# A change to a kernel

A Trainium2 kernel in raw Bass. Each change is traced through the code before it is run; then its result is given, and at the end why.

## The inputs

From the reference program:

~~~python
kernel_name = 'mk_adaln_ffn_d1_seqx_r4_637a3e'
_drawn_inputs = setup_inputs
def setup_inputs(seed: int=0):
    np.random.seed(seed)
    _w = jnp.asarray
    def _rec_inputs():
        import jax
        import jax.numpy as jnp
        _rk = jax.random.key(seed)
        x = -0.000125 + 0.9999 * jax.random.normal(jax.random.fold_in(_rk, 1), (32, 64, 256), jnp.float32)
        _lenS = 64 - jax.random.randint(jax.random.fold_in(_rk, 7), (32,), 0, max(1, 64 // 4) + 1, jnp.int32)
        _lenS2 = 64 - jax.random.randint(jax.random.fold_in(_rk, 8), (32,), 0, max(1, 64 // 4) + 1, jnp.int32)
        cond_1024 = jax.random.uniform(jax.random.fold_in(_rk, 11), (32, 256), jnp.float32, 0.0, 0.999927)
        return (x, cond_1024)
    x, cond_1024 = _rec_inputs()
    def _L0_cond_setup():
        import jax, jax.numpy as jnp
        import numpy as np
        DT = 0.001
        key = jax.random.key(seed)
        k1, k2 = jax.random.split(key)
        inputs = jax.random.normal(k1, (16, 512, 256), dtype=jnp.float32)
        initial_state = jax.random.uniform(k2, (16, 256), dtype=jnp.float32)
        return {'inputs': inputs, 'initial_state': initial_state}
    _L0_cond_all = _L0_cond_setup()
    _L0_cond_in = {k: v for k, v in _L0_cond_all.items() if k in ()}
    del _L0_cond_all
    def _L0_ffn_setup():
        import jax, jax.numpy as jnp
        import numpy as np
        HID, FFN, E, K = (256, 1024, 8, 2)
        CAP_FACTOR = 1.25
        key = jax.random.key(seed)
        k1, k2, k3, k4 = jax.random.split(key, 4)
        B, T = (4, 512)
        x = jax.random.normal(k1, (B, T, HID), dtype=jnp.float32)
        router_w = jax.random.normal(k2, (E, HID), dtype=jnp.float32) * 0.02
        w1 = jax.random.normal(k3, (E, HID, FFN), dtype=jnp.float32) * 0.02
        w2 = jax.random.normal(k4, (E, FFN, HID), dtype=jnp.float32) * 0.02
        return {'x': x, 'router_w': router_w, 'w1': w1, 'w2': w2}
    _L0_ffn_all = _L0_ffn_setup()
    _L0_ffn_in = {k: v for k, v in _L0_ffn_all.items() if k in ('router_w', 'w1', 'w2')}
    del _L0_ffn_all
    return {'x': x, 'cond_1024': cond_1024, 'L0_ffn_router_w': _L0_ffn_in['router_w'], 'L0_ffn_w1': _L0_ffn_in['w1'], 'L0_ffn_w2': _L0_ffn_in['w2']}
def setup_inputs(seed=0):
    import zlib
    import numpy as np
    out = dict(_drawn_inputs(seed))
    spreads = {}
    factors = {}
    for name, (base, spread) in spreads.items():
        noise = np.random.default_rng([zlib.crc32(name.encode()), seed]).standard_normal(out[name].shape)
        drawn = base * np.exp(spread * noise) if base else spread * noise
        out[name] = jnp.asarray(drawn.astype(out[name].dtype))
    for name, factor in factors.items():
        out[name] = (out[name] * factor).astype(out[name].dtype)
    return out
~~~

## The kernel

This version passes the check below. Parts that the changes do not touch are left out, as marked.

~~~python
from contextlib import ExitStack
import concourse.bass as bass
import numpy as np
from concourse import mybir
F32 = mybir.dt.float32
F32R = mybir.dt.float32r
BF16 = mybir.dt.bfloat16
I32 = mybir.dt.int32
U32 = mybir.dt.uint32
ALU = mybir.AluOpType
ACT = mybir.ActivationFunctionType
AX_X = mybir.AxisListType.X
P = 128
DT = np.float32(0.001)
SPIKE = float(np.float32(1.0) / DT)
TOP_K = 2
CAP_FACTOR = 1.25
HALF_ULP = 2.0 ** -25
RUN_MAX = 0.49
FAR = 4096.0
def adaln_ffn_kernel(nc, x, cond, router_w, w1, w2, out):
    B, T, H = x.shape
    E, _, FFN = w1.shape
    N = B * T
    TILES = N // P
    BPT = P // T
    KC = H // P
    FC = FFN // P
    CH = FC // 2
    CAP = max(1, int(CAP_FACTOR * N / E * TOP_K))
    ST = 2
    SLOTS = ST * P
    PAIRS = P
    HALF = PAIRS // 2
    EVENTS = P
    JM = 8
    D = E // 2
    MI = 3
    LIST = 2 * JM
    FINE = 2.0 ** -17
    X_MAX = RUN_MAX / (T * float(DT)) - 0.05
    WARM_START = 8
    WARM = (4, 4, 4, 6)
    WARM_MID = (3, 6, 3, 3, 2, 3)
    XG = TILES // 2
    SIGN_GROUPS = (1, 3, 5, 6)
    PLAIN_GROUPS = tuple(g for g in range(XG) if g not in SIGN_GROUPS)
    GW = 2 * H
    x_tiles = x.rearrange("(j h) t c -> (h t) j c", h=BPT)
    out_tiles = out.rearrange("(j h) t c -> (h t) j c", h=BPT)
    out_rows = out.rearrange("b t c -> (b t) c")
    x_in_rows = x.rearrange("b t c -> (b t) c")
    w1_rows = w1.rearrange("e h f -> (e h) f")
    with ExitStack() as ctx:
        def sb(name, shape, dt=F32):
            return ctx.enter_context(nc.sbuf_tensor(name, shape, dt))
        def psum(name, shape, dt=F32):
            return ctx.enter_context(nc.psum_tensor(name, shape, dt))
        def sem(name):
            return ctx.enter_context(nc.semaphore(name))
        cum_seq = sb("cum_seq", [P, P])
        cum_tile = sb("cum_tile", [P, P], BF16)
        zone = sb("zone", [P, P + B - 2], BF16)
        zone_half = sb("zone_half", [P, P + B - 2], BF16)
        tri = sb("tri", [2 * B, 2, 2, B])
        head_row = sb("head_row", [1, P], BF16)
        slot_neg = sb("slot_neg", [P, ST])
        channel_row = sb("channel_row", [1, H], BF16)
        fine_row = sb("fine_row", [1, H], BF16)
        middle_row = sb("middle_row", [1, H], BF16)
        list_no = sb("list_no", [2 * B, LIST])
        above = sb("above", [P, 1])
        ones_b = sb("ones_b", [P, P], BF16)
        odd_from = sb("odd_from", [P, 2 * E], BF16)
        ident = sb("ident", [P, P])
        ident_b = sb("ident_b", [P, P], BF16)
        none_b = sb("none_b", [P, E], BF16)
        ident3 = sb("ident3", [3 * B, B], BF16)
        slot1 = sb("slot1", [P, SLOTS], BF16)
        slot_no = sb("slot_no", [P, ST])
        first_two = sb("first_two", [P, TOP_K * E])
        desc = sb("desc", [P, E])
        cond3 = sb("cond3", [3 * B, H])
        theta = sb("theta", [3 * B, H])
        theta_r = sb("theta_r", [3 * B, H])
        theta_mid = sb("theta_mid", [3 * B, H], BF16)
        theta3 = sb("theta3", [3 * B, H], BF16)
        in_range = sb("in_range", [3 * B, H])
        spread = sb("spread", [3 * B, B, T], BF16)
        router_rows = sb("router_rows", [E, H])
        routerT = sb("routerT", [P, KC, E])
        router_s = sb("router_s", [P, KC, E])
        router_r = sb("router_r", [P, KC, E])
        router3 = sb("router3", [P, 3, KC, E], BF16)
        x_sb = sb("x_sb", [P, TILES, H])
        RING = 4
        rate = sb("rate", [P, RING, 2, H])
        spare_sb = sb("spare_sb", [P, TILES, H])
        zero1 = sb("zero1", [P, 1])
        floors = sb("floors", [P, RING, 2, H], BF16)
        cum_r = sb("cum_r", [P, P], F32R)
        x_hi = sb("x_hi", [P, RING, 2, H], F32R)
        x_lo = sb("x_lo", [P, RING, 2, H], F32R)
# ... lines 104 to 150 left out
        PI = 4
# ... lines 152 to 154 left out
        spare_theta = spare_sb[:, :, :].rearrange("p j c -> p (j c)")
        ev_pair = sb("ev_pair", [P, D, PAIRS])
        map_got = sb("map_got", [P, D, MI])
        pair_map = sb("pair_map", [P, ST, E, HALF], BF16)
        w1_index = sb("w1_index", [P, D], I32)
        w1_got = sb("w1_got", [P, D, FFN])
        w2_sb = sb("w2_sb", [P, E, FC, H])
        hT = spare_theta[:, 0:2 * FC * PAIRS].rearrange(
            "p (d f n) -> p d f n", d=2, f=FC)
        y = rate[:, 0, :, :]
        y_hi = sb("y_hi", [PAIRS, 2, H], F32R)
        y_lo = sb("y_lo", [PAIRS, 2, H], F32R)
        pairs = sb("pairs", [PAIRS, D, PI])
        pair_a = sb("pair_a", [PAIRS, D])
        pair_gate = sb("pair_gate", [PAIRS, D])
        to_out = sb("to_out", [PAIRS, D, SLOTS], F32R)
        ffn_out = floors[:, 0:2, :, :].rearrange("p a b c -> p (a b c)").bitcast(F32).rearrange(
            "p (t c) -> p t c", t=ST)
# ... lines 173 to 175 left out
        NV = 1 + 1 + 2 + 2 * ST * E + ST * TOP_K
# ... lines 177 to 202 left out
        GQ = 4
        NQ = TILES // GQ
        V = 28
# ... lines 206 to 210 left out
        g_w2 = w2_flat[:, size:2 * size].rearrange("p (s f c) -> p s f c", s=2, f=FC)
        g_h = w1_got[:, :, :].rearrange("p d f -> p (d f)").rearrange("p (f n) -> p f n", f=FC)
        g_acc = x_sb
        bank = [psum(f"bank{i}", [P, 512]) for i in range(8)]
# ... lines 215 to 232 left out
        zone_set = sem("zone_set")
        x_seen = sem("x_seen")
        cums = sem("cums")
        floored = sem("floored")
        signed = sem("signed")
        weighed = sem("weighed")
        events_set = sem("events_set")
        window_set = sem("window_set")
        positions_set = sem("positions_set")
        levels_set = sem("levels_set")
        offsets = sem("offsets")
        counts_set = sem("counts_set")
        more_set = sem("more_set")
        lists_set = sem("lists_set")
        fetched = sem("fetched")
        fetched_more = sem("fetched_more")
        level_rows = sem("level_rows")
        spiked = sem("spiked")
        spiked2 = sem("spiked2")
        level_set = sem("level_set")
        apart_set = sem("apart_set")
        turned_s = sem("turned_s")
        spikesT_out = sem("spikesT_out")
        spikesT_out2 = sem("spikesT_out2")
        info_set = sem("info_set")
        lead_set = sem("lead_set")
        lead_mats = sem("lead_mats")
        lead_ones_set = sem("lead_ones_set")
        lead_counts = sem("lead_counts")
        far_set = sem("far_set")
        far_in = sem("far_in")
        inactive_set = sem("inactive_set")
        limit_set = sem("limit_set")
        logits = sem("logits")
        shift_set = sem("shift_set")
        exps = sem("exps")
        chose = sem("chose")
        ranked = sem("ranked")
        routes = sem("routes")
        placed = sem("placed")
        placed2 = sem("placed2")
        channels_set = sem("channels_set")
        pairs_set = sem("pairs_set")
        maps_set = sem("maps_set")
        info_set2 = sem("info_set2")
        mapped = sem("mapped")
        map_out = sem("map_out")
        combined = sem("combined")
        out_set = sem("out_set")
        rows_clear = sem("rows_clear")
        index_set = sem("index_set")
        rows_in = sem("rows_in")
        y_ready = sem("y_ready")
        pairs_mapped = sem("pairs_mapped")
        few_in = sem("few_in")
        indexed = sem("indexed")
        pair_mm = sem("pair_mm")
        paired = sem("paired")
        w1_in = [sem(f"w1_in{i}") for i in range(D)]
        h_ready = sem("h_ready")
        h_done = sem("h_done")
        y_set = sem("y_set")
        y_hi_set = sem("y_hi_set")
        y_lo_set = sem("y_lo_set")
        added = sem("added")
        summed_up = sem("summed_up")
        verdict_mm = sem("verdict_mm")
        verdict_set = sem("verdict_set")
        warm_set = sem("warm_set")
        warmed = sem("warmed")
        turned = sem("turned")
        turned_out = sem("turned_out")
        gx_in = sem("gx_in")
        g_vec = sem("g_vec")
        g_rates = sem("g_rates")
        g_cums = sem("g_cums")
        g_xts = sem("g_xts")
        g_logits = sem("g_logits")
        g_max = sem("g_max")
        g_exps = sem("g_exps")
        g_hot = sem("g_hot")
        g_ranks = sem("g_ranks")
        g_routed = sem("g_routed")
        w_in = [sem("w_in0"), sem("w_in1")]
        h_mm = sem("h_mm")
        h_act = sem("h_act")
        y_mm = sem("y_mm")
        y_add = sem("y_add")
        out_done = sem("out_done")
        CUM = [bank[i] for i in (0, 1, 2, 6)]
        q4_ps = bank[3][:, 0:H]
        q_ps = bank[3][0:B, 0:H]
        q_act_ps = bank[3][B:2 * B, 0:H]
        offset_ps = bank[4][0:2 * B, 0:1]
        end_ps = bank[4][0:2 * B, 1:2]
        list_ps = bank[5][:, 64:64 + ST * (2 * LIST + 1)].rearrange("p (t i) -> p t i", t=ST)
        more_ps = bank[7][:, 32:32 + ST * 2 * LIST].rearrange("p (t q i) -> p t q i", t=ST, q=2)
        levels_ps = [bank[k][:, 0:H] for k in (0, 3)]
        turned_ps = [bank[k][:, 0:KC * P].rearrange("p (k s) -> p k s", k=KC) for k in (1, 6)]
        lead_ps = bank[3][:, 0:ST]
        logit_s = bank[7][:, 0:ST * E].rearrange("p (t e) -> p t e", t=ST)
        rank_ps_s = bank[5][:, 0:ST * 2 * E].rearrange("p (t e) -> p t e", t=ST)
        pair_place_ps = bank[4][:, 128:128 + ST * E].rearrange("p (t e) -> p t e", t=ST)
        event_place_ps = bank[5][:, 160:160 + ST * E].rearrange("p (t e) -> p t e", t=ST)
        pair_ps = bank[0][:, 32:32 + PI * D].rearrange("p (d i) -> p d i", d=D)
        verdict_ps = bank[6][0:1, 0:1]
        MAP = [bank[i][:, 0:MI] for i in (0, 1, 6, 7)]
        OUT = [bank[t][:, 0:H] for t in range(ST)]
        HID = [[bank[2], bank[3]], [bank[4], bank[5]]]
        Y = [bank[6][:, 0:H], bank[7][:, 0:H]]
        csum = bank[0][:, 0:KC * P].rearrange("p (k n) -> p k n", k=KC)
        logit = bank[1][:, 0:E]
        rank_ps = bank[2][:, 0:TOP_K * E]
        total_ps = bank[3][:, 0:TOP_K * E]
        def wait_floors(engine, g):
            if g in SIGN_GROUPS:
                engine.wait_ge(signed, SIGN_GROUPS.index(g) + 1)
            else:
                engine.wait_ge(floored, PLAIN_GROUPS.index(g) + 1)
        block = ctx.enter_context(nc.Block())
# ... lines 353 to 383 left out
        def _(pool):
# ... lines 385 to 403 left out
            def numbers(out, pattern, base=0, step=0):
                return g.iota(out, pattern, base=base, channel_multiplier=step,
                              allow_small_or_imprecise_dtypes=True)
            numbers(channel_row[:, :], [[1, H]]).then_inc(consts, 1)
            g.memset(above[:, :], 2.0 ** -60).then_inc(masks, 1)
# ... lines 409 to 458 left out
            def gather(d):
                pool.wait_ge(cleared, d + 1)
                pool.wait_ge(indexed, d + 1)
                g.indirect_dma_start(
                    out=w1_got[:, d, :], out_offset=None, in_=w1_rows[:, :],
                    in_offset=bass.IndirectOffsetOnAxis(ap=w1_index[:, d:d + 1], axis=0),
                    bounds_check=E * H - 1, oob_is_err=False, compute_op=ALU.bypass).then_inc(w1_in[d], 16)
# ... lines 466 to 483 left out
        MASKS = 26
        @block.tensor
        def _(pe):
            def keep_warm(n):
                for _ in range(n):
                    nc.tensor.matmul(bank[2][:, 0:4 * P], ones_b[:, :],
                                     ones_b[:, :].unsqueeze(1).to_broadcast([P, 4, P]), start=True, stop=True)
            def cumulate(g):
                if g >= len(CUM):
                    wait_floors(pe, g - len(CUM))
                pe.wait_ge(cum_r_set, 1)
                pe.wait_ge(rates, g + 1)
                nc.tensor.matmul(CUM[g % 4][:, 0:GW], cum_r[:, :], x_hi[:, g % RING, :, :].rearrange("p j c -> p (j c)"),
                                 start=True, stop=False)
                pe.wait_ge(rests, g + 1)
                nc.tensor.matmul(CUM[g % 4][:, 0:GW], cum_r[:, :], x_lo[:, g % RING, :, :].rearrange("p j c -> p (j c)"),
# ... lines 500 to 507 left out
            def weigh(g):
                wait_floors(pe, g)
                part = zone_half if g in SIGN_GROUPS else zone
                for i in range(2):
                    at = B - 2 - BPT * (2 * g + i)
                    mm = nc.tensor.matmul(q4_ps, part[:, at:at + P], floors[:, g % RING, i, :],
                                          start=False, stop=(g == XG - 1 and i == 1))
                mm.then_inc(weighed, 1)
            pe.wait_ge(ones_set, 1)
# ... lines 517 to 523 left out
            for g in range(XG):
                cumulate(g)
                if g == 0:
                    pe.wait_ge(masks, 8)
                    pe.wait_ge(zone_set, 2 * BPT + 1)
                    nc.tensor.matmul(q4_ps, head_row[:, :], fine_row[:, :], start=True, stop=False)
                    nc.tensor.matmul(q4_ps, ones_b[0:1, :], middle_row[:, :], start=False, stop=False)
                if g:
# ... lines 532 to 535 left out
            pe.wait_ge(events_set, 1)
            for i, at in enumerate((offset_ps, end_ps)):
                nc.tensor.matmul(at, tri[B:2 * B, i, :, :], events[B:2 * B, :], start=True, stop=True).then_inc(offsets, 1)
            keep_warm(WARM_MID[1])
            pe.wait_ge(positions_set, 1)
            pe.wait_ge(lists_set, 1)
            for t in range(ST):
                mm = nc.tensor.matmul(list_ps[:, t, :], batch_of[:, t * P:(t + 1) * P], lists[:, :], start=True, stop=True)
            mm.then_inc(fetched, 1)
            pe.wait_ge(levels_set, 1)
            for t in range(ST):
                nc.tensor.matmul(levels_ps[t], batch_of[B:2 * B, t * P:(t + 1) * P], levels[B:2 * B, :],
                                 start=True, stop=True).then_inc(level_rows, 1)
            pe.wait_ge(more_set, 2)
            for t in range(ST):
                mm = nc.tensor.matmul(more_ps[:, t, :, :], batch_of[0:B, t * P:(t + 1) * P], more_lists[:, :], start=True, stop=True)
            mm.then_inc(fetched_more, 1)
            keep_warm(WARM_MID[2])
            for t in range(ST):
                pe.wait_ge((spiked, spiked2)[t], 1)
                for k in range(KC):
                    mm = nc.tensor.matmul(turned_ps[t][:, k, :], spikes[:, t, k * P:(k + 1) * P], ident_b[:, :], start=True, stop=True)
                mm.then_inc(turned_s, 1)
            pe.wait_ge(info_set, 1)
            nc.tensor.matmul(lead_ps[:, 0:1], cum_tile[:, :], info[:, 0, 1:2], start=True, stop=True)
            nc.tensor.matmul(lead_ps[:, 1:2], cum_tile[:, :], info[:, 1, 1:2], start=True, stop=False)
            nc.tensor.matmul(lead_ps[:, 1:2], ones_b[:, :], info[:, 0, 1:2], start=False, stop=True).then_inc(lead_counts, 1)
            pe.wait_ge(router3_set, 1)
            for t in range(ST):
                pe.wait_ge((spikesT_out, spikesT_out2)[t], 1)
                for i, k in ((i, k) for i in range(3) for k in range(KC)):
                    mm = nc.tensor.matmul(logit_s[:, t, :], spikesT[:, k, t * P:(t + 1) * P], router3[:, i, k, :],
                                          start=(i == 0 and k == 0), stop=(i == 2 and k == KC - 1))
            mm.then_inc(logits, 1)
            keep_warm(WARM_MID[3])
            pe.wait_ge(lead_mats, ST)
            pe.wait_ge(lead_ones_set, 1)
            pe.wait_ge(chose, 1)
            for t in range(ST):
                mm = nc.tensor.matmul(rank_ps_s[:, t, :], lead_cum[:, t, :], chosen[:, t, :], start=True, stop=(t == 0))
                if t:
                    mm = nc.tensor.matmul(rank_ps_s[:, t, :], lead_ones[:, :], chosen[:, 0, :], start=False, stop=True)
            mm.then_inc(ranked, 1)
            keep_warm(WARM_MID[4])
            pe.wait_ge(routes, 1)
            for t in range(ST):
                nc.tensor.matmul(event_place_ps[:, t, :], cum_tile[:, :], routed[:, t, :], start=True, stop=False)
                for u in range(ST):
                    nc.tensor.matmul(event_place_ps[:, t, 1:E:2], ones_b[:, :], routed[:, u, 0:E:2],
                                     start=False, stop=False, skip_group_check=True)
                mm = nc.tensor.matmul(event_place_ps[:, t, :], ones_b[:, :], routed[:, 0, :] if t else none_b[:, :],
                                      start=False, stop=True)
            mm.then_inc(placed, 1)
            for t in range(ST):
                nc.tensor.matmul(pair_place_ps[:, t, :], ones_b[:, :], odd_from[:, 0:E], start=True, stop=False)
                if t:
                    nc.tensor.matmul(pair_place_ps[:, t, :], lead_ones[:, :], routed[:, 0, :], start=False, stop=False)
                mm = nc.tensor.matmul(pair_place_ps[:, t, :], lead_cum[:, t, :], routed[:, t, :], start=False, stop=True)
            mm.then_inc(placed2, 1)
            keep_warm(WARM_MID[5])
            def make_map(d):
                n = 0
                if d == 0:
                    pe.wait_ge(channels_set, 1)
                    pe.wait_ge(pairs_set, 1)
                for e in (2 * d, 2 * d + 1):
                    pe.wait_ge(maps_set, e + 1)
                    for t in range(ST):
                        mm = nc.tensor.matmul(MAP[d], ev_lane[:, t, e, :], ev_info[:, t, e, :],
                                              start=(n == 0), stop=(n == 2 * ST - 1))
                        n += 1
                mm.then_inc(mapped, 1)
            def take_pairs():
                pe.wait_ge(info_set2, 1)
                pe.wait_ge(pairs_mapped, E)
                for d in range(D):
                    for side in range(2):
                        at = slice(side * HALF, (side + 1) * HALF)
                        for t in range(ST):
                            mm = nc.tensor.matmul(pair_ps[at, d, :], pair_map[:, t, 2 * d + side, :], pair_info[:, t, :, 2 * d + side],
                                                  start=(t == 0), stop=(t == ST - 1))
                mm.then_inc(pair_mm, 1)
            def hidden(d):
                pe.wait_ge(w1_in[d], 16)
                pe.wait_ge(map_out, d + 1)
                for half in range(2):
                    if d >= 2:
                        pe.wait_ge(h_done, 2 * (d - 2) + half + 1)
                    for i in range(CH):
                        f = half * CH + i
                        mm = nc.tensor.matmul(HID[d % 2][half][:, i * PAIRS:(i + 1) * PAIRS],
                                              w1_got[:, d, f * P:(f + 1) * P], ev_pair[:, d, :], start=True, stop=True)
                    mm.then_inc(h_ready, 1)
            def project(d):
                pe.wait_ge(map_out, D)
                if d >= 2:
                    pe.wait_ge(y_set, d - 1)
                for f in range(FC):
                    if f % CH == 0:
                        pe.wait_ge(h_done, 2 * d + f // CH + 1)
                    for side in range(2):
                        if f == 0:
                            pe.wait_ge(w2_in[2 * d + side], 16)
                        at = slice(side * HALF, (side + 1) * HALF)
                        mm = nc.tensor.matmul(Y[d % 2][at, :], hT[:, d % 2, f, at], w2_sb[:, 2 * d + side, f, :],
                                              start=(f == 0), stop=(f == FC - 1))
                mm.then_inc(y_ready, 1)
            def combine(d):
                pe.wait_ge(paired, d + 1)
                if d == D - 1:
                    pe.wait_ge(y_set, d + 1)
                    for t in range(ST):
                        nc.tensor.matmul(OUT[t], to_out[:, d, t * P:(t + 1) * P].bitcast(F32), y[:, d % 2, :],
                                         start=False, stop=True).then_inc(combined, 1)
                else:
                    pe.wait_ge(y_hi_set, d + 1)
                    pe.wait_ge(y_lo_set, d + 1)
                    for t in range(ST):
                        nc.tensor.matmul(OUT[t], to_out[:, d, t * P:(t + 1) * P], y_hi[:, d % 2, :], start=(d == 0), stop=False)
                        nc.tensor.matmul(OUT[t], to_out[:, d, t * P:(t + 1) * P], y_lo[:, d % 2, :],
                                         start=False, stop=False).then_inc(combined, 1)
            for d in range(D):
                make_map(d)
                keep_warm(WARM[d])
            hidden(0)
            project(0)
            take_pairs()
            hidden(1)
            hidden(2)
            project(1)
            combine(0)
            hidden(3)
            project(2)
            combine(1)
            project(3)
            combine(2)
            combine(3)
            pe.wait_ge(summed_up, 1)
            nc.tensor.matmul(verdict_ps, fine_sum[:, :], carry_f[:, :], start=True, stop=True).then_inc(verdict_mm, 1)
            pe.wait_ge(verdict_set, 1)
            with pe.If(pe.value_load(verdict[0:1, 0:1]) != P * NV):
                pe.wait_ge(added, 16 * ST)
                pe.sem_inc(y_mm, 1)
                for k in range(KC):
                    mm = nc.tensor.transpose(bank[0][:, k * B:(k + 1) * B], cond3[0:B, k * P:(k + 1) * P], ident[0:B, 0:B])
                mm.then_inc(turned, 1)
                pe.wait_ge(turned_out, 1)
                with pe.Fori(0, TILES) as j:
                    pe.wait_ge(g_rates, j + 2)
                    for k in range(KC):
                        mm = nc.tensor.matmul(csum[:, k, :], g_rate[:, k * P:(k + 1) * P], cum_seq[:, :], start=True, stop=True)
                    mm.then_inc(g_cums, 1)
                    pe.wait_ge(g_xts, j + 1)
                    for k in range(KC):
                        mm = nc.tensor.matmul(logit, g_xt[:, k, :], routerT[:, k, :], start=(k == 0), stop=(k == KC - 1))
                    mm.then_inc(g_logits, 1)
                    pe.wait_ge(g_hot, j + 1)
                    nc.tensor.matmul(rank_ps, cum_tile[:, :], g_oh[:, :], start=True, stop=True)
                    nc.tensor.matmul(total_ps, ones_b[:, :], g_oh[:, :], start=True, stop=True).then_inc(g_ranks, 1)
                pe.wait_ge(g_routed, 1)
                with pe.Fori(0, E // 2) as pair:
                    for side in range(2):
                        with pe.Fori(0, NQ) as q:
                            step = (pair * 2 + side) * NQ + q
                            pe.wait_ge(w_in[side], pair * 32 + 32)
                            for f in range(FC):
                                if f < 2:
                                    pe.wait_ge(h_act, step * FC + 1)
                                else:
                                    pe.wait_ge(h_act, step * FC + f)
                                for k in range(KC):
                                    mm = nc.tensor.matmul(bank[f % 2][:, 0:GQ * P], g_w1[:, side, k, f * P:(f + 1) * P],
                                                          g_XT[:, k, bass.ds(q * (GQ * P), GQ * P)],
                                                          start=(k == 0), stop=(k == KC - 1))
                                mm.then_inc(h_mm, 1)
                            pe.wait_ge(h_act, step * FC + FC + 1)
                            pe.wait_ge(y_add, step * GQ + 1)
                            for s in range(GQ):
                                for f in range(FC):
                                    mm = nc.tensor.matmul(bank[2 + s][:, 0:H], g_h[:, f, s * P:(s + 1) * P], g_w2[:, side, f, :],
                                                          start=(f == 0), stop=(f == FC - 1))
                            mm.then_inc(y_mm, 1)
        @block.scalar
        def _(act):
            for i in range(1, 3):
                act.dma_start(cond3[i * B:(i + 1) * B, :], cond).then_inc(small_in, 16)
            act.dma_start(router_rows[:, :], router_w).then_inc(few_in, 16)
            def clear_got(d):
                nc.scalar.copy(w1_got[:, d, :], zero1[:, 0:1].to_broadcast([P, FFN])).then_inc(cleared, 1)
            act.wait_ge(warm_set, 2)
            clear_got(0)
            act.wait_ge(masks, 5)
            nc.scalar.copy(cum_r[:, :], cum_seq[:, :]).then_inc(cum_r_set, 1)
            def take_rates(g):
                act.wait_ge(x_in[g], 16)
                if g >= RING:
                    act.wait_ge(cums, g - RING + 1)
                nc.scalar.activation(x_hi[:, g % RING, :, :].rearrange("p j c -> p (j c)"),
                                     x_sb[:, 2 * g:2 * g + 2, :].rearrange("p j c -> p (j c)"), ACT.Relu).then_inc(rates, 1)
            def sign_floors(g):
                act.wait_ge(cums, g + 1)
                if g >= RING:
                    act.wait_ge(weighed, g - RING + 1)
                nc.scalar.activation(floors[:, g % RING, :, :].rearrange("p j c -> p (j c)"), CUM[g % 4][:, 0:GW],
                                     ACT.Sign, bias=above[:, 0:1]).then_inc(signed, 1)
            take_rates(0)
            take_rates(1)
            act.wait_ge(theta_rest, 1)
            nc.scalar.copy(theta3[B:2 * B, :], theta_r[B:2 * B, :]).then_inc(theta_set, 1)
            act.wait_ge(masks, 6)
            take_rates(2)
            take_rates(3)
            sign_floors(1)
            take_rates(4)
            take_rates(5)
            sign_floors(3)
            take_rates(6)
            take_rates(7)
            sign_floors(5)
            sign_floors(6)
            nc.scalar.activation(warm[:, 1:2], warm[:, 0:1], ACT.Exp).then_inc(warmed, 1)
            act.wait_ge(weighed, XG)
            nc.scalar.activation(signs[B:2 * B, :], q_act_ps, ACT.Sign,
                                 accum_out=events[B:2 * B, 0:1]).then_inc(events_set, 1)
            nc.scalar.activation(levels[B:2 * B, :], q_act_ps, ACT.Copy, bias=1.0).then_inc(levels_set, 1)
            act.wait_ge(masks, MASKS)
            act.wait_ge(window_set, 1)
            nc.scalar.activation(lists[B:2 * B, LIST:2 * LIST], list_no[B:2 * B, :], ACT.Identity,
                                 bias=offset[B:2 * B, :]).then_inc(positions_set, 1)
            clear_got(1)
            def gelu(d):
                if d >= 2:
                    act.wait_ge(y_ready, d - 1)
                for half in range(2):
                    act.wait_ge(h_ready, 2 * d + half + 1)
                    nc.scalar.activation(hT[:, d % 2, half * CH:(half + 1) * CH, :].rearrange("p f n -> p (f n)"),
                                         HID[d % 2][half][:, 0:CH * PAIRS], ACT.Gelu, scale=SPIKE).then_inc(h_done, 1)
            act.wait_ge(level_rows, ST)
            act.wait_ge(level_set, 1)
            nc.scalar.activation(apart[:, :], levels_ps[1], ACT.Square, scale=-1.0, bias=level[:, 1:2]).then_inc(apart_set, 1)
            act.wait_ge(apart_set, 1)
            nc.scalar.activation(spikes[:, 1, :], apart[:, :], ACT.Relu, scale=-1.0, bias=1.0).then_inc(spiked2, 1)
            act.wait_ge(lead_set, 1)
            nc.scalar.activation(lead_ones[:, :], ones_b[:, :], ACT.Copy, scale=lead[:, 0:1]).then_inc(lead_ones_set, 1)
            act.wait_ge(turned_s, ST)
            nc.scalar.copy(spikesT[:, :, P:2 * P], turned_ps[1]).then_inc(spikesT_out2, 1)
            act.wait_ge(inactive_set, 2)
            for t in range(ST):
                nc.scalar.activation(limit[:, t, :], first_two[:, :], ACT.Identity, scale=inactive[:, t:t + 1],
                                     bias=room_left[:, t:t + 1]).then_inc(limit_set, 1)
            clear_got(2)
            clear_got(3)
            act.wait_ge(shift_set, 1)
            nc.scalar.activation(expo[:, :, :], shifted[:, :, :], ACT.Exp).then_inc(exps, 1)
            act.wait_ge(warmed, 1)
            nc.scalar.activation(warm[:, 2:3], warm[:, 0:1], ACT.Gelu).then_inc(warmed, 1)
            def round_y(d):
                act.wait_ge(y_set, d + 1)
                if d >= 2:
                    act.wait_ge(combined, ST * (d - 1))
                nc.scalar.copy(y_hi[:, d % 2, :], y[:, d % 2, :]).then_inc(y_hi_set, 1)
            def check_x():
                for g in range(XG):
                    act.wait_ge(x_in[g], 16)
                nc.scalar.activation(x_over[:, :, :].rearrange("p j c -> p (j c)"), x_sb[:, :, :].rearrange("p j c -> p (j c)"),
                                     ACT.Relu, bias=x_bound[:, 0:1], accum_out=faults[:, 0:1]).then_inc(x_seen, 1)
            for d in range(D):
                gelu(d)
                if d >= 1:
                    round_y(d - 1)
                if d == 2:
                    check_x()
            act.wait_ge(verdict_set, 1)
            with act.If(act.value_load(verdict[0:1, 0:1]) != P * NV):
                act.wait_ge(added, 16 * ST)
                act.sem_inc(h_act, 1)
                with act.Fori(0, TILES) as j:
                    act.wait_ge(g_max, j + 1)
                    nc.scalar.activation(g_e[:, :], logit, ACT.Exp, bias=g_one[:, 1:2]).then_inc(g_exps, 1)
                with act.Fori(0, E * NQ) as step:
                    for f in range(FC):
                        act.wait_ge(h_mm, step * FC + f + 1)
                        if f == 0:
                            act.wait_ge(y_mm, step + 1)
                        nc.scalar.activation(g_h[:, f, :], bank[f % 2][:, 0:GQ * P], ACT.Gelu).then_inc(h_act, 1)
        @block.vector
        def _(dve):
            v = nc.vector
            steps = [0]
            def link(ins):
                steps[0] += 1
                ins.then_inc(vec, 1)
                dve.wait_ge(vec, steps[0])
            def loose(ins):
                steps[0] += 1
                ins.then_inc(vec, 1)
            v.memset(warm[:, 0:1], 0.0).then_inc(warm_set, 1)
            v.memset(zero1[:, :], 0.0).then_inc(warm_set, 1)
            loose(v.memset(carry_f[:, :], 1.0))
            loose(v.memset(zone[:, :], 0.0))
            loose(v.memset(zone_half[:, :], 0.0))
            loose(v.memset(head_row[:, :], 0.0))
            dve.wait_ge(vec, steps[0])
            for row, col in ((0, B - 2), (T, B - 1)):
                v.memset(zone[row:row + T, col:col + B + 1:B], 1.0).then_inc(zone_set, 1)
                v.memset(zone_half[row:row + T, col:col + B + 1:B], 0.5).then_inc(zone_set, 1)
            v.memset(head_row[:, 0:B], 1.0).then_inc(zone_set, 1)
            loose(v.memset(none_b[:, :], 0.0))
            dve.wait_ge(masks, 3)
            loose(v.tensor_scalar(spread[:, :, :], ident3[:, :].unsqueeze(2).to_broadcast([3 * B, B, T]), SPIKE, None, ALU.mult))
            dve.wait_ge(small_in, 3 * 16)
            link(v.tensor_scalar(theta[:, :], cond3[:, :], -1.0, HALF_ULP, ALU.add, ALU.add))
            link(v.tensor_copy(theta3[:, :], theta[:, :]))
            steps[0] += 1
            v.tensor_tensor(theta_r[:, :], theta[:, :], theta3[:, :], ALU.subtract).then_inc(vec, 1)
            dve.wait_ge(vec, steps[0])
            v.tensor_copy(theta_mid[2 * B:, :], theta_r[2 * B:, :]).then_inc(theta_rest, 1)
            def take_rests(g):
                dve.wait_ge(rates, g + 1)
                if g >= RING:
                    dve.wait_ge(cums, g - RING + 1)
                v.scalar_tensor_tensor(x_lo[:, g % RING, :, :].rearrange("p j c -> p (j c)"),
                                       x_sb[:, 2 * g:2 * g + 2, :].rearrange("p j c -> p (j c)"), 0.0,
                                       x_hi[:, g % RING, :, :].rearrange("p j c -> p (j c)"),
                                       ALU.max, ALU.subtract).then_inc(rests, 1)
            def take_floors(g):
                dve.wait_ge(cums, g + 1)
                if g >= RING:
                    dve.wait_ge(weighed, g - RING + 1)
                v.tensor_scalar(floors[:, g % RING, :, :].rearrange("p j c -> p (j c)"), CUM[g % 4][:, 0:GW],
                                0.0, -0.5, ALU.is_ge, ALU.add).then_inc(floored, 1)
# ... lines 867 to 877 left out
            dve.wait_ge(router_out, 1)
            loose(v.tensor_scalar(router_s[:, :, :], routerT[:, :, :], SPIKE, None, ALU.mult))
            take_rests(5)
            dve.wait_ge(vec, steps[0])
# ... lines 882 to 915 left out
            link(v.tensor_tensor(picked_more[:, :, :, :], more_ps, own[:, :, :].unsqueeze(2).to_broadcast([P, ST, 2, LIST]), ALU.mult))
            with nc.allow_low_precision("one term of a row is not zero, and it has at most eight bits"):
                v.tensor_reduce(info[:, :, :], picked_more[:, :, :, :], AX_X, ALU.add).then_inc(info_set, 1)
            dve.wait_ge(info_set, 1)
# ... lines 920 to 948 left out
            def make_lanes(e):
                for t in range(ST):
                    ins = v.tensor_scalar(ev_lane[:, t, e, :], slot1[:, 0:EVENTS], event_at[:, t, e:e + 1], None, ALU.is_equal)
                ins.then_inc(maps_set, 1)
            def make_index(d):
                dve.wait_ge(mapped, d + 1)
                link(v.tensor_copy(map_got[:, d, :], MAP[d]))
                v.scalar_tensor_tensor(w1_index[:, d:d + 1], map_got[:, d, 0:1], 2 * d * H - 1 + FAR, map_got[:, d, 1:2],
                                       ALU.add, ALU.add).then_inc(indexed, 1)
            def pair_events(d):
                v.tensor_scalar(ev_pair[:, d, :], slot1[:, 0:PAIRS], map_got[:, d, 2:3], None, ALU.is_equal).then_inc(map_out, 1)
            def take_y(d):
                dve.wait_ge(y_ready, d + 1)
                if d >= 2:
                    dve.wait_ge(combined, ST * (d - 1))
                v.tensor_scalar(y[:, d % 2, :], Y[d % 2], pair_gate[:, d:d + 1], None, ALU.mult).then_inc(y_set, 1)
            def rest_y(d):
                dve.wait_ge(y_hi_set, d + 1)
                v.tensor_tensor(y_lo[:, d % 2, :], y[:, d % 2, :], y_hi[:, d % 2, :], ALU.subtract).then_inc(y_lo_set, 1)
# ... lines 968 to 995 left out
            link(v.tensor_tensor(gate2[:, :], expo[:, :, 1], top_inv[:, :], ALU.mult))
            for k, (dst, gate) in enumerate(((gates_a, gate1), (gates_b, gate2))):
                loose(v.tensor_tensor(dst[:, :, :], kept[:, :, k * E:(k + 1) * E],
                                      gate[:, :].unsqueeze(2).to_broadcast([P, ST, E]), ALU.mult))
# ... lines 1000 to 1020 left out
            C = 1
# ... lines 1022 to 1026 left out
            C += 2
            for first, room in ((0, HALF), (1, PAIRS)):
                loose(v.tensor_scalar(faults[:, C:C + ST * D].rearrange("p (t e) -> p t e", t=ST),
                                      places[:, :, first:E:2], -float(room), None, ALU.add))
# ... lines 1031 to 1056 left out
            with dve.If(dve.value_load(verdict[0:1, 0:1]) != P * NV):
# ... lines 1058 to 1062 left out
                def set_up(ins):
                    setup[0] += 1
                    ins.then_inc(turned_out, 1)
                    dve.wait_ge(turned_out, setup[0])
# ... lines 1067 to 1072 left out
                with dve.Fori(0, TILES) as j:
                    done = [0]
                    def link(ins):
                        done[0] += 1
                        ins.then_inc(g_vec, 1)
                        dve.wait_ge(g_vec, j * V + done[0])
# ... lines 1079 to 1093 left out
                    for k in range(KC):
                        link(v.tensor_tensor(spk[:, k * BPT:(k + 1) * BPT, 0], fl[:, k * BPT:(k + 1) * BPT, 0],
                                                     floor_stateT[:, k, bass.ds(j * BPT, BPT)], ALU.subtract))
                    v.tensor_scalar(g_xt[:, :, :], g_sp[:, :, :], SPIKE, None, ALU.mult).then_inc(g_xts, 1)
                    dve.wait_ge(g_xts, j + 1)
                    link(v.tensor_copy(g_XT[:, :, bass.ds(j * P, P)], g_xt[:, :, :]))
# ... lines 1100 to 1136 left out
_INS = ["x", "cond_1024", "L0_ffn_router_w", "L0_ffn_w1", "L0_ffn_w2"]
_OUTS = [((32, 64, 256), "float32")]
def kernel(**inputs):
# ... lines 1140 to 1145 left out
    for name in _INS:
        a = _np.ascontiguousarray(inputs[name])
        arrays[f"in_{name}_dram"] = a
        args.append(nc.dram_tensor(f"in_{name}_dram", a.shape, _mybir.dt.from_np(a.dtype), kind="ExternalInput").ap())
    for i, (shape, dtype) in enumerate(_OUTS):
        dt = _mybir.dt.from_np(_np.dtype(dtype))
        args.append(nc.dram_tensor(f"out_{i}_dram", shape, dt, kind="ExternalOutput").ap())
    adaln_ffn_kernel(nc, *args)
    r = _run(nc, [arrays], core_ids=[0])
    return r.results[0]["out_0_dram"]
~~~

## The check

Each version is built for the chip and then run in the instruction-level simulator with its race detector on. The run must end, and the outputs must be finite and agree with the reference within bounds. A version can fail by a data race, a semaphore race, a deadlock, NaN or inf, wrong values, a read of memory that it has not written, or a refusal by the build. The simulator fills memory that was never written with NaN and refuses most reads of bytes that still belong to an earlier tile.

## Change 1, to the kernel above

~~~diff
--- before.py
+++ after.py
@@ -41,6 +41,7 @@
     X_MAX = RUN_MAX / (T * float(DT)) - 0.05
     WARM_START = 8
     WARM = (4, 4, 4, 6)
+    FIRST_PARTS = (3, 5, 7)
     WARM_MID = (3, 6, 3, 3, 2, 3)
     XG = TILES // 2
     SIGN_GROUPS = (1, 3, 5, 6)
@@ -289,6 +290,8 @@
         pair_mm = sem("pair_mm")
         paired = sem("paired")
         w1_in = [sem(f"w1_in{i}") for i in range(D)]
+        h_first = sem("h_first")
+        h_first_done = sem("h_first_done")
         h_ready = sem("h_ready")
         h_done = sem("h_done")
         y_set = sem("y_set")
@@ -615,24 +618,35 @@
                             mm = nc.tensor.matmul(pair_ps[at, d, :], pair_map[:, t, 2 * d + side, :], pair_info[:, t, :, 2 * d + side],
                                                   start=(t == 0), stop=(t == ST - 1))
                 mm.then_inc(pair_mm, 1)
+            def first_bank(f):
+                n = sum(last < f for last in FIRST_PARTS)
+                i = f - (FIRST_PARTS[n - 1] + 1 if n else 0)
+                return bank[2 + n][:, i * PAIRS:(i + 1) * PAIRS]
             def hidden(d):
                 pe.wait_ge(w1_in[d], 16)
                 pe.wait_ge(map_out, d + 1)
                 for half in range(2):
-                    if d >= 2:
-                        pe.wait_ge(h_done, 2 * (d - 2) + half + 1)
+                    if d == 2:
+                        pe.wait_ge(h_first_done, len(FIRST_PARTS))
+                    elif d > 2:
+                        pe.wait_ge(h_done, 2 * (d - 3) + half + 1)
                     for i in range(CH):
                         f = half * CH + i
-                        mm = nc.tensor.matmul(HID[d % 2][half][:, i * PAIRS:(i + 1) * PAIRS],
-                                              w1_got[:, d, f * P:(f + 1) * P], ev_pair[:, d, :], start=True, stop=True)
-                    mm.then_inc(h_ready, 1)
+                        to = first_bank(f) if d == 0 else HID[d % 2][half][:, i * PAIRS:(i + 1) * PAIRS]
+                        mm = nc.tensor.matmul(to, w1_got[:, d, f * P:(f + 1) * P], ev_pair[:, d, :], start=True, stop=True)
+                        if d == 0 and f in FIRST_PARTS:
+                            mm.then_inc(h_first, 1)
+                    if d:
+                        mm.then_inc(h_ready, 1)
             def project(d):
                 pe.wait_ge(map_out, D)
                 if d >= 2:
                     pe.wait_ge(y_set, d - 1)
                 for f in range(FC):
-                    if f % CH == 0:
-                        pe.wait_ge(h_done, 2 * d + f // CH + 1)
+                    if d == 0:
+                        pe.wait_ge(h_first_done, sum(last < f for last in FIRST_PARTS) + 1)
+                    elif f % CH == 0:
+                        pe.wait_ge(h_done, 2 * (d - 1) + f // CH + 1)
                     for side in range(2):
                         if f == 0:
                             pe.wait_ge(w2_in[2 * d + side], 16)
@@ -763,11 +777,19 @@
             nc.scalar.activation(lists[B:2 * B, LIST:2 * LIST], list_no[B:2 * B, :], ACT.Identity,
                                  bias=offset[B:2 * B, :]).then_inc(positions_set, 1)
             clear_got(1)
+            def first_gelu():
+                at = 0
+                for n, last in enumerate(FIRST_PARTS):
+                    act.wait_ge(h_first, n + 1)
+                    nc.scalar.activation(hT[:, 0, at:last + 1, :].rearrange("p f n -> p (f n)"),
+                                         bank[2 + n][:, 0:(last + 1 - at) * PAIRS],
+                                         ACT.Gelu, scale=SPIKE).then_inc(h_first_done, 1)
+                    at = last + 1
             def gelu(d):
                 if d >= 2:
                     act.wait_ge(y_ready, d - 1)
                 for half in range(2):
-                    act.wait_ge(h_ready, 2 * d + half + 1)
+                    act.wait_ge(h_ready, 2 * (d - 1) + half + 1)
                     nc.scalar.activation(hT[:, d % 2, half * CH:(half + 1) * CH, :].rearrange("p f n -> p (f n)"),
                                          HID[d % 2][half][:, 0:CH * PAIRS], ACT.Gelu, scale=SPIKE).then_inc(h_done, 1)
             act.wait_ge(level_rows, ST)
@@ -799,10 +821,10 @@
                     act.wait_ge(x_in[g], 16)
                 nc.scalar.activation(x_over[:, :, :].rearrange("p j c -> p (j c)"), x_sb[:, :, :].rearrange("p j c -> p (j c)"),
                                      ACT.Relu, bias=x_bound[:, 0:1], accum_out=faults[:, 0:1]).then_inc(x_seen, 1)
-            for d in range(D):
+            first_gelu()
+            for d in range(1, D):
                 gelu(d)
-                if d >= 1:
-                    round_y(d - 1)
+                round_y(d - 1)
                 if d == 2:
                     check_x()
             act.wait_ge(verdict_set, 1)
~~~

### Trace

1. The diff, hunk by hunk.
- It adds the constant `FIRST_PARTS = (3, 5, 7)`.
- It adds semaphores `h_first` and `h_first_done`.
- `first_bank(f)` selects bank 2, 3 or 4. `hidden(0)` writes there and increments `h_first`. `hidden(d>=1)` keeps HID and `h_ready`, with new reuse waits for d=2 and d=3.
- `project(0)` waits on `h_first_done`; `project(d>=1)` waits on `h_done` with its base lowered by 2.
- `first_gelu` reads banks 2..4 and writes `hT[:, 0, ...]`. `gelu(d)` has its `h_ready` base lowered by 2.
- The scalar loop becomes `first_gelu()`, then d = 1..3.

2. Indices of `first_bank`. For f=0..3, n=0 and i=f, so bank 2 columns 0:512. For f=4, `3 < 4` gives n=1, i=4-4=0. For f=5, `5 < 5` is false, so n=1, i=1, and bank 3 columns 0:256 are filled. For f=6, n=2, i=6-6=0; f=7 gives i=1, bank 4 columns 0:256. Each matmul output is 128 fp32 columns inside one 2 KiB bank. Each is its own group with start and stop, so clearing written-bits cannot damage a sibling that is already complete.

3. Does `h_first` reach what the reader expects? Increments sit on f=3, 5 and 7, giving 1, 2, 3. `first_gelu` waits 1, 2, 3. Matmuls complete in program order on TensorE, so the increment on f=3 covers f=0..2. Trip n=0 reads bank 2 columns 0:512 into `hT[:, 0, 0:4]`. Trip n=1 has at=4, last=5, reads 2*128 columns of bank 3 into 4:6. Trip n=2 has at=6 and reads bank 4 into 6:8. Element counts match: 512, 256, 256. All eight f are written exactly once.

4. Do PE and ACT meet in a bank during `hidden(0)`? When ACT reads bank 2, PE is at f>=4, in banks 3 and 4. When ACT reads bank 3, PE is in bank 4. Bank 4 is read only after f=7. No pair shares a bank × quadrant.

5. `project(0)`: f=0..3 waits 0+1=1; f=4 and 5 wait 2; f=6 and 7 wait 3. These match the parts of `hT[:, 0]` just listed. ACT needs only `hidden(0)` for them, and PE issues `hidden(0)` before `project(0)`, so no cycle arises here.

6. `hidden(1)` writes HID[1], banks 4 and 5, with no reuse wait of its own. Bank 4 was read by the third first gelu. Is that read ordered? PE has already executed `pe.wait_ge(h_first_done, ... + 1)` with value 3 at f=6 of `project(0)`, and the third increment comes from that read's completion. That wait stands before `hidden(1)` in the PE stream. Bank 5 has no reader among the first gelus.

7. Reuse by `hidden(2)`: banks 2 and 3, wait `h_first_done >= 3`, so both readers are complete. `hidden(3)`: banks 4 and 5, waits `h_done >= 2*(3-3)+half+1` = 1, 2. With the renumbering, `gelu(1)` produces exactly `h_done` 1 and 2, after reading bank 4 and then bank 5.

8. Renumbered counts. `h_ready` increments: d=1 gives 1, 2; d=2 gives 3, 4; d=3 gives 5, 6. `gelu(1)` waits 1, 2; `gelu(2)` 3, 4; `gelu(3)` 5, 6. `project(1)` waits `h_done` 1, 2; `project(2)` 3, 4; `project(3)` 5, 6. These are the same engines, one producer per semaphore, so no other increment can meet a wait. A wait on `h_done` or `h_ready` in left-out lines would see a maximum of 6 instead of 8; no printed line outside the changed functions waits on either, and the hidden ones are not guessed at.

9. hT slots. `first_gelu` writes slot 0 with no wait on y, as before. `gelu(2)` overwrites slot 0 after `y_ready >= 1`, incremented by the last matmul of `project(0)`. `gelu(1)` writes slot 1, first use. `gelu(3)` waits `y_ready >= 2`. The split does not leave any of slot 0's eight f unwritten.

10. What else lives in bank 4 when `hidden(0)` writes it? Formerly the first gelu data used banks 2 and 3 only, and bank 4 was written by `hidden(1)`, after `take_pairs` waited on `info_set2` and `pairs_mapped >= E`. Now f=6 and 7 write columns 0:256 earlier, and `pair_place_ps` is columns 128:144 of bank 4. Could the vector engine still be reading it? The reading lines are left out. The printed evidence: `make_map(0)` waits `channels_set` and `pairs_set` before using `ev_info`, whose third mapped column becomes the pair number in `pair_events` (`slot1 == map_got[:, d, 2:3]`). That pair number can only derive from `pair_place_ps`, so the placement has been read before `pairs_set`, and PE passed that wait before `hidden(0)`. The later fault check reads `places[:, :, first:E:2]`, a name other than the PSUM view. `hidden(0)` also waits `map_out >= 1`, a vector increment further along. A later direct read of `pair_place_ps` in left-out lines would race, but nothing printed shows one.

11. The other tenants of bank 4 are `offset_ps` and `end_ps`, columns 0 and 1. The `offset` value feeds the positions, then lists, fetched rows and routes, all of which precede the maps by data dependence. `end_ps` serves the same window stage, but its read is left out. Bank 3's earlier tenants (`q4_ps`, `levels_ps[1]`, `lead_ps`) face the same entry point of `hidden(0)` as before, with fewer columns. Bank 2's `keep_warm` matmuls are PE's own and in order.

12. Scalar stream: old order was gelu(0), gelu(1), round_y(0), gelu(2), round_y(1), check_x, gelu(3), round_y(2). The new order is identical with `first_gelu` first. `round_y(0)` waits on `y_set >= 1`, fed by `project(0)`, which of the scalar steps listed needs only `first_gelu`. `gelu(1)` needs `hidden(1)`, which follows `project(0)` and `take_pairs` on PE. `take_pairs` needs vector or pool work independent of `gelu(1)`. No cycle appears.

13. Legality: ACT reads fp32 PSUM from one bank and writes SBUF; the Trainium skill's PSUM page allows both. Two semaphores more against the 256 on the core, of which some are reserved, fit the printed list, which is a little above a hundred, with a short unseen stretch. No SBUF or PSUM is added.

14. Forecast: the counts, banks and slots all agree. The riskiest new access is `hidden(0)`'s write of bank 4 over `pair_place_ps`, closed by `pe.wait_ge(pairs_set, 1)` together with `map_out >= 1`, with a remainder resting on left-out vector lines. A bank 4 race is the leading alternative; a pass is expected.

Verdict before the run: it passes the check (chance of passing: 83 in 100).

### Result

The version passed the check. It also gave the right result on a Trainium2 chip.

## Why change 1 passed

A near version failed with a data race:

~~~text
PsumBankConflict: PSUM bank conflict (core 0): Activation READ(bank3) and the earlier PE WRITE(bank3) both use PSUM bank 3, partitions 0-31, and nothing orders them: the earlier instruction is PE instruction #172 and engine Activation is only synchronized with PE instructions through #170.
Prior Instruction I-502 :  PE Matmult out=[dt.float32@bank3_set+384:[[512, 128], [1, 128]]] in=[dt.float32@ev_pair_set:[[512, 128], [1, 128]], dt.float32@w1_got_set+896:[[4096, 128], [1, 128]]] start_tensor_calc=True stop_tensor_calc=True tile_size=(128, 128) tile_position=(0, 0)  update:S[h_first]++1
[cut]
~~~

From that version to this one:

~~~diff
--- before.py
+++ after.py
@@ -619,4 +619,8 @@
                                                   start=(t == 0), stop=(t == ST - 1))
                 mm.then_inc(pair_mm, 1)
+            def first_bank(f):
+                n = sum(last < f for last in FIRST_PARTS)
+                i = f - (FIRST_PARTS[n - 1] + 1 if n else 0)
+                return bank[2 + n][:, i * PAIRS:(i + 1) * PAIRS]
             def hidden(d):
                 pe.wait_ge(w1_in[d], 16)
@@ -629,6 +633,6 @@
                     for i in range(CH):
                         f = half * CH + i
-                        mm = nc.tensor.matmul(HID[d % 2][half][:, i * PAIRS:(i + 1) * PAIRS],
-                                              w1_got[:, d, f * P:(f + 1) * P], ev_pair[:, d, :], start=True, stop=True)
+                        to = first_bank(f) if d == 0 else HID[d % 2][half][:, i * PAIRS:(i + 1) * PAIRS]
+                        mm = nc.tensor.matmul(to, w1_got[:, d, f * P:(f + 1) * P], ev_pair[:, d, :], start=True, stop=True)
                         if d == 0 and f in FIRST_PARTS:
                             mm.then_inc(h_first, 1)
@@ -779,5 +783,5 @@
                     act.wait_ge(h_first, n + 1)
                     nc.scalar.activation(hT[:, 0, at:last + 1, :].rearrange("p f n -> p (f n)"),
-                                         HID[0][at // CH][:, at % CH * PAIRS:(last % CH + 1) * PAIRS],
+                                         bank[2 + n][:, 0:(last + 1 - at) * PAIRS],
                                          ACT.Gelu, scale=SPIKE).then_inc(h_first_done, 1)
                     at = last + 1
~~~

The delicate place is the overlap that `FIRST_PARTS` creates: ACT starts a gelu while PE is still in `hidden(0)`. The wait `act.wait_ge(h_first, n + 1)` orders ACT only behind the matmuls up to that part's last f. It is enough only if PE's later matmuls go to another bank, which `first_bank` arranges: f 0 to 3 in bank 2, 4 and 5 in bank 3, 6 and 7 in bank 4.

The near version kept `HID[d % 2][half]`, so f 4 to 7 all lay in bank 3. Its second gelu, released after f=5, read columns 0:256 of bank 3 while f=6 and f=7 wrote columns 256:512. The message names the write at `bank3_set+384`, which is f=7 (3 * 128), as PE #172. ACT was synchronized only through #170, two matmuls earlier, which is f=5.

The rule comes from the message and from the Trainium skill's PSUM page: two engines may not use one bank × quadrant at once, disjoint columns included.

The new tenancy of bank 4 is ordered for `hidden(1)` by `project(0)`, whose f=6 waits for `h_first_done` of 3 before `hidden(1)` writes bank 4.

The trace in hindsight. The forecast was right. Step 4 decided it, with steps 2 and 3 giving the banks and step 6 the reuse of bank 4.

Step 13 is false: "the printed list, which is a little above a hundred". The printed declarations make 93 semaphores before the change and 95 after; the limit is not in question on those.

Steps 10 and 11 rested on left-out vector lines. "can only derive from `pair_place_ps`" was an inference. The simulator pass settles, for the simulated run, that no left-out read of bank 4 is unordered with `hidden(0)`. The chip run shows only a right result there.

To carry over. When a PSUM result is handed to another engine in parts while the writer continues, check that each part's later matmuls lie in a different bank (or quadrant) from the part being read, since disjoint columns do not separate them. Check also that each newly used bank's old readers and next writer are ordered.
